# A change to a kernel

A Trainium2 kernel in raw Bass. Each change is traced through the code before it is run; then its result is given, and at the end why.

## The kernel

This version passes the check below. Parts that the changes do not touch are left out, as marked.

~~~python
from contextlib import ExitStack
import concourse.bass as bass
from concourse import mybir
F32 = mybir.dt.float32
F32R = mybir.dt.float32r
BF16 = mybir.dt.bfloat16
I32 = mybir.dt.int32
ALU = mybir.AluOpType
ACT = mybir.ActivationFunctionType
AX_X = mybir.AxisListType.X
P = 128
B, T, D = 4, 512, 128
NT = B * T // P
TPB = T // P
# ... lines 15 to 23 left out
        self.ident = self.sb("ident", [P, P])
        self.ident16 = self.sb("ident16", [P, P], BF16)
        self.eps = self.sb("eps", [P, 1])
        self.bank = [ctx.enter_context(nc.psum_tensor(f"bank{i}", [P, 512], F32)) for i in range(8)]
    def sb(self, name, shape, dt=F32, ctx=None):
        return (ctx or self.ctx).enter_context(self.nc.sbuf_tensor(name, shape, dt))
    def sem(self, name):
        s = self.nc.alloc_semaphore(name=name)
        self.own.append(s)
        return s
# ... lines 34 to 37 left out
class Link:
    def __init__(self, eng, sem, waited=None):
        self.eng, self.sem, self.n, self.base, self.waited = eng, sem, 0, 0, waited
    def __call__(self, ins):
# ... lines 42 to 44 left out
        if self.waited is not None:
            self.eng.sem_inc(self.waited, 1)
# ... lines 47 to 51 left out
def bcast(ap, *dims):
    return bass.AP(ap.tensor, ap.offset, [ap.ap[0], *dims])
class Norm:
# ... lines 55 to 66 left out
    def statistics(self, dve, link, src):
# ... lines 68 to 73 left out
        dve.tensor_scalar(self.vare[:], self.mv[:, :, 1], LN_EPS, None, ALU.add).then_inc(self.var_ready, 1)
# ... lines 75 to 88 left out
    def tensor(self, pe, src=None, ready=None):
        k = self.k
        src = k.xn if src is None else src
        ready = self.xn_ready if ready is None else ready
        for g in range(B):
            pe.wait_ge(ready, 4 * (g + 1))
# ... lines 95 to 97 left out
    def scalar_copy(self, act):
        k = self.k
        for g in range(B):
            act.wait_ge(self.turned, g + 1)
            act.activation(k.xnT[:, g * T:(g + 1) * T], k.bank[g][:], ACT.Copy).then_inc(self.xnT_ready, 1)
def layer_attention(k, tag, w_qkv, b_qkv, w_out, b_out, w1_rpe, b1_rpe, w2_rpe, b2_rpe):
# ... lines 104 to 115 left out
    NN, NR, NV = 4, 4, 12
# ... lines 117 to 121 left out
    with ExitStack() as ctx:
        def sb(name, shape, dt=F32):
            return k.sb(f"{tag}_{name}", shape, dt, ctx)
        def sem(name):
            return k.sem(f"{tag}_{name}")
# ... lines 127 to 156 left out
        waited, order, pool_order, act_order = sem("waited"), sem("order"), sem("pool_order"), sem("act_order")
# ... lines 158 to 185 left out
        def _(pool):
            k.clear_past()
            link = Link(pool, pool_order, waited)
# ... lines 189 to 194 left out
            pool.tensor_tensor(k.x[:], k.x[:], bcast(bout[:, 0:1], (0, NT), (1, D)), ALU.add).then_inc(x_ready, 1)
# ... lines 196 to 198 left out
            with pool.Fori(0, B - 1) as b:
# ... lines 200 to 208 left out
                pool.sem_inc(waited, 1)
# ... lines 210 to 214 left out
                pool.sem_inc(waited, 1)
                link(pool.tensor_copy(v1[:, :, :, 0:HD], v[:, bass.ds(b * TPB + TPB, TPB), :].rearrange("p j (h d) -> p j h d", d=HD)))
                pool.sem_inc(v1_ready, 1)
                link.end(2 * (2 * 3) + 1, B - 1)
        @block.scalar
        def _(act):
# ... lines 221 to 231 left out
            act.wait_ge(pool_order, 1)
# ... lines 233 to 237 left out
            with act.Fori(0, B) as b:
                def copy_parts(hp):
# ... lines 240 to 242 left out
                    act.activation(qkT[:, hp, :, :].rearrange("p s t -> p (s t)"), k.bank[6][:].bitcast(BF16), ACT.Copy).then_inc(parts_ready, 1)
                copy_parts(0)
                for step in range(U - GROUP + LEAVE + 1):
# ... lines 246 to 248 left out
                    if 0 <= u < U and u % 2 == 0:
                        act.wait_ge(prob_turned, b * U + u + 1 + NR)
                        act.wait_ge(mixed, b * H + u // TPB + 1)
                        act.activation(probT[:, u % NV, :], k.bank[2 + u % 2][:], ACT.Copy).then_inc(probT_ready[0], 1)
                    if step < U:
# ... lines 254 to 256 left out
                        act.activation(prob[:, u % NR, :], neg[:, u % NN, :], ACT.Exp, bias=nmax[:, u % NN, :], scale=-1.0).then_inc(exped, 1)
                    g = (step - LEAVE) // GROUP
                    if step >= LEAVE and (step - LEAVE) % GROUP == 0:
                        act.wait_ge(mixed, b * H + (g + 1) * GH + NV // TPB)
                        act.wait_ge(mix_back, b * NG + g + 1)
                        act.activation(mixT[:, g % 2, :, :].rearrange("p h t -> p (h t)"), k.bank[4 + g % 2][:], ACT.Copy).then_inc(mixT_ready, 1)
            for g in range(B):
                act.wait_ge(o_turned, g + 1)
                act.activation(oT[:, g * T:(g + 1) * T], k.bank[g][:], ACT.Copy).then_inc(oT_ready, 1)
        @block.vector
        def _(dve):
            link = Link(dve, order)
            for s, n in ((biased, 2), (exped, NN), (prob_turned, NR), (mixed, NV // TPB), (probT_ready[0], 1), (probT_ready[1], 1),
                         (mixT_ready, 2), (mix_back, 2), (o_ready, 1), (parts_ready, 1), (scored, 1)):
                dve.sem_inc(s, n)
# ... lines 272 to 292 left out
            for t in range(NT):
# ... lines 294 to 299 left out
                dve.tensor_tensor(qk[:, t, 1, :], ps[:, D:2 * D], bqkv[:, D:2 * D], ALU.add).then_inc(qkv_ready, 1)
                if t == TPB - 1:
                    split_first_batch()
            with dve.Fori(0, B) as b:
                link.start(b, NG)
                for step in range(U - GROUP + SCALE_O + 1):
# ... lines 306 to 310 left out
                    if step < U:
# ... lines 312 to 317 left out
                        dve.sem_inc(waited, 1)
                        key0 = bias[:, h, T - 1 + j * P:T + j * P]
                        keys_back = bcast(key0, (-1, T))
                        dve.tensor_tensor_reduce(out=neg[:, u % NN, :], in0=k.bank[u % 2][:], in1=keys_back,
                                                 scale=-1.0, scalar=3e38, op0=ALU.add, op1=ALU.min, accum_out=nmax[:, u % NN, :]).then_inc(biased, 1)
                    if step >= SCALE_O and (step - SCALE_O) % GROUP == 0:
                        g = (step - SCALE_O) // GROUP
                        dve.wait_ge(mix_back, b * NG + g + 3)
                        dve.sem_inc(waited, 1)
                        ov = k.bank[7][:].rearrange("p (h j d) -> p h j d", j=TPB, d=VW)
                        link(dve.reciprocal(rsum[:], ov[:, :, :, HD]))
                        dst = o[:, bass.ds(b * TPB, TPB), g * GH * HD:(g + 1) * GH * HD].rearrange("p j (h d) -> p h j d", d=HD)
                        dve.tensor_tensor(dst, ov[:, :, :, 0:HD], rsum[:].unsqueeze(3).to_broadcast([P, GH, TPB, HD]), ALU.mult).then_inc(o_ready, 1)
                link.end(NG, B)
            dve.wait_ge(x_ready, 1)
            for g in range(B):
                dve.wait_ge(projected, g + 1)
                xb = k.x[:, g * TPB:(g + 1) * TPB, :].rearrange("p j d -> p (j d)")
                dve.tensor_tensor(xb, xb, k.bank[4 + g][:], ALU.add).then_inc(added, 1)
        @block.tensor
        def _(pe):
            pe.wait_ge(act_order, 1)
# ... lines 340 to 350 left out
            with pe.Fori(0, B) as b:
# ... lines 352 to 361 left out
                for step in range(U - GROUP + BACK + 1):
# ... lines 363 to 373 left out
                    if 0 <= u < U:
                        h, c = u // TPB, u % TPB
                        g = h // GH
                        if c == 0:
# ... lines 378 to 381 left out
                            for ready in probT_ready:
                                pe.wait_ge(ready, b * (U // 2) + 2 * h + 3)
# ... lines 384 to 390 left out
                    if 0 <= u < U:
                        pe.wait_ge(exped, b * U + u + 1 + NN)
                        pe.wait_ge(probT_ready[u % 2], b * (U // 2) + u // 2 + 1)
                        for c in range(TPB):
                            last = pe.transpose(k.bank[2 + u % 2][:, c * P:(c + 1) * P], prob[:, u % NR, c * P:(c + 1) * P], k.ident[:])
                        last.then_inc(prob_turned, 1)
                    if step >= BACK and (step - BACK) % GROUP == 0:
# ... lines 398 to 400 left out
                        for i in range(GH):
                            last = pe.transpose(k.bank[7][:, i * P:(i + 1) * P], mixT[:, g % 2, i, :], k.ident[:])
                        last.then_inc(mix_back, 1)
            pe.wait_ge(o_ready, NG * B + 1)
            for g in range(B):
                for j in range(TPB):
                    last = pe.transpose(k.bank[g][:, j * P:(j + 1) * P], o[:, g * TPB + j, :], k.ident[:])
# ... lines 408 to 413 left out
def layer_moe_experts(k, tag, gate_w, w1, w2):
# ... lines 415 to 421 left out
    with ExitStack() as ctx:
        def sb(name, shape, dt=F32):
            return k.sb(f"{tag}_{name}", shape, dt, ctx)
        def sem(name):
            return k.sem(f"{tag}_{name}")
# ... lines 427 to 452 left out
        gate = sb("gate", [P, NT])
# ... lines 454 to 456 left out
        order, pool_order, number_made = sem("order"), sem("pool_order"), sem("number_made")
# ... lines 458 to 467 left out
        def _(sp):
            sp.dma_start(gw[:], gate_w).then_inc(loaded_gw, 16)
            sp.sem_inc(w_used, 2)
            with sp.Fori(0, E // 2) as i:
                for s in range(2):
                    sp.wait_ge(w_used, i * 2 + s + 1)
                    sp.dma_start(w1s[:, s, :], w1[bass.ds(i * 2 + s, 1), :, :].rearrange("e d f -> d (e f)")).then_inc(loaded_w[s], 16)
                    sp.dma_start(w2s[:, s, :, :], w2[bass.ds(i * 2 + s, 1), :, :].rearrange("e (t p) d -> p (e t) d", p=P))\
                        .then_inc(loaded_w[s], 16)
        @block.gpsimd
        def _(pool):
# ... lines 479 to 482 left out
            pool.sem_inc(pick_used, 2)
# ... lines 484 to 487 left out
            with pool.Fori(0, E // 2) as i:
                for s in range(2):
                    pool.wait_ge(pick_used, i * 2 + s + 1)
                    pool.tensor_copy(own[:, s, :], slots[:, bass.ds(i * 2 + s, 1), :].rearrange("p e j -> p (e j)")).then_inc(own_ready, 1)
                    pool.wait_ge(own_ready, i * 2 + s + 1)
                    pool.sem_inc(own_seen, 1)
# ... lines 494 to 498 left out
        def _(act):
# ... lines 500 to 502 left out
            act.activation(xpart[:, 0, :, :], k.xn[:], ACT.Copy).then_inc(part_made, 1)
            act.wait_ge(shifted, 1)
            act.activation(probs[:], probs[:], ACT.Exp).then_inc(exped, 1)
            for i in range(2):
                act.wait_ge(part_taken, i + 1)
                act.activation(xpart[:, i + 1, :, :], left[:], ACT.Copy).then_inc(part_made, 1)
            act.activation(table[:], k.eps[:], ACT.Gelu)
            with act.Fori(0, E // 2) as i:
                for s in range(2):
# ... lines 512 to 514 left out
                    act.activation(xin[:], k.bank[0][:], ACT.Copy).then_inc(xin_copied, 1)
# ... lines 516 to 521 left out
        def _(dve):
            link = Link(dve, order)
            dve.sem_inc(gelu_done, 2)
            dve.sem_inc(out_added, B)
            dve.sem_inc(h_ready, 1)
            dve.sem_inc(y_done, 1)
            dve.sem_inc(y_ready, 1)
            dve.sem_inc(place_ready, 2)
# ... lines 530 to 535 left out
            dve.tensor_tensor(probs[:], logits, bcast(lmax[:, 0:1], (1, NT), (0, E)), ALU.subtract).then_inc(shifted, 1)
            dve.wait_ge(exped, 1)
            link(dve.tensor_reduce(psum_e[:], probs[:], AX_X, ALU.add))
            link(dve.reciprocal(prec[:], psum_e[:]))
            link(dve.tensor_tensor(probs[:], probs[:], bcast(prec[:, 0:1], (1, NT), (0, E)), ALU.mult))
# ... lines 541 to 549 left out
            link(dve.tensor_tensor_scan(count[:], ones[:], chosen[:], 0.0, ALU.mult, ALU.add))
            link(dve.tensor_tensor(slot[:], count[:], chosen[:], ALU.mult))
            dve.tensor_scalar(slot[:], slot[:], -1.0, None, ALU.add).then_inc(slot_ready, 1)
# ... lines 553 to 555 left out
            with dve.Fori(0, E // 2) as i:
                for s in range(2):
                    e = i * 2 + s
                    dve.tensor_copy(gate[:], gates[:, bass.ds(e, 1), :].rearrange("p e j -> p (e j)")).then_inc(gate_ready, 1)
# ... lines 560 to 565 left out
                    for n in range(B):
                        dve.wait_ge(out_ready, e * B + n + 1)
                        for j in range(TPB):
                            t = n * TPB + j
                            last = dve.scalar_tensor_tensor(k.x[:, t, :], k.bank[OUT_BANKS[n]][:, j * D:(j + 1) * D], gate[:, t:t + 1],
                                                            k.x[:, t, :], ALU.mult, ALU.add)
# ... lines 572 to 574 left out
        def _(pe):
            norm.tensor(pe)
            pe.wait_ge(loaded_gw, 16)
            pe.transpose(k.bank[4][:, 0:E], gw[:], k.ident[0:E, 0:E]).then_inc(gwT_turned, 1)
# ... lines 579 to 587 left out
            for j in range(TPB):
                last = pe.transpose(k.bank[6][0:R, j * P:(j + 1) * P], probs[:, j * B:(j + 1) * B, :].rearrange("p n e -> p (n e)"), k.ident[:])
            last.then_inc(rows_turned, 1)
            pe.wait_ge(slot_ready, 1)
            for j in range(TPB):
                last = pe.transpose(k.bank[7][:, j * R:(j + 1) * R], slot[:, j * P:(j + 1) * P], k.ident[0:R, 0:R])
# ... lines 594 to 611 left out
            def expert(i, s, more):
# ... lines 613 to 623 left out
                pe.sem_inc(pick_used, 1)
# ... lines 625 to 635 left out
                pe.sem_inc(w_used, 1)
# ... lines 637 to 648 left out
            with pe.Fori(0, E // 2 - 1) as i:
# ... lines 650 to 653 left out
def layer_linear_attention(k, tag, Wq, Wk, Wv, Wo, bo, gamma, beta):
    nc = k.nc
    with ExitStack() as ctx:
        def sb(name, shape, dt=F32):
            return k.sb(f"{tag}_{name}", shape, dt, ctx)
        def sem(name):
            return k.sem(f"{tag}_{name}")
# ... lines 661 to 684 left out
        order, pool_order = sem("order"), sem("pool_order")
# ... lines 686 to 698 left out
        def _(pool):
# ... lines 700 to 702 left out
            pool.tensor_tensor(xb[:], k.xn[:], bcast(bov[:, 0:1], (0, NT), (1, D)), ALU.add).then_inc(pool_order, 1)
            pool.tensor_tensor(k.x[:], k.x[:], bcast(bet[:, 0:1], (0, NT), (1, D)), ALU.add).then_inc(pool_order, 1)
        @block.scalar
        def _(act):
            norm.scalar_sqrt(act)
            norm.scalar_copy(act)
            for t in range(NT):
                act.wait_ge(qmax_ready, t + 1)
                act.wait_ge(v_ready, t + 1)
                act.activation(qe[:, t, :], k.bank[4 + t % 2][:, 0:D], ACT.Exp, bias=nqmax[:, t:t + 1], accum_out=qsum[:, t:t + 1]).then_inc(qe_ready, 1)
            for b in range(B):
                act.wait_ge(kmax_ready, b + 1)
                act.activation(keT[:, b, :], k.bank[6 + b % 2][:], ACT.Exp, bias=nkmax[:, b:b + 1], accum_out=ksum[:, b:b + 1]).then_inc(ke_ready, 1)
            for b in range(B):
                act.wait_ge(q_turned, b + 1)
                act.activation(qeT[:, b, :], k.bank[2 + b % 2][:], ACT.Copy).then_inc(qT_copied, 1)
            norm2.scalar_sqrt(act)
        @block.vector
        def _(dve):
            link = Link(dve, order)
# ... lines 723 to 744 left out
            dve.wait_ge(pool_order, 2)
            for t in range(NT):
                dve.wait_ge(out_done, t // TPB + 1)
                last = dve.scalar_tensor_tensor(r[:, t, :], k.bank[6 + (t // TPB) % 2][:, (t % TPB) * D:(t % TPB + 1) * D], rq[:, t:t + 1], xb[:, t, :],
                                                ALU.mult, ALU.add)
# ... lines 750 to 758 left out
            link(dve.tensor_tensor(r[:], r[:], bcast(gam[:, 0:1], (0, NT), (1, D)), ALU.mult))
            dve.tensor_tensor(k.x[:], k.x[:], r[:], ALU.add)
        @block.tensor
        def _(pe):
# ... lines 763 to 774 left out
            for b in range(B):
# ... lines 776 to 778 left out
                for j in range(TPB):
                    last = pe.transpose(k.bank[2 + b % 2][:, j * P:(j + 1) * P], qe[:, b * TPB + j, :], k.ident[:])
                last.then_inc(q_turned, 1)
            for b in range(B):
# ... lines 783 to 785 left out
                for j in range(TPB):
                    last = pe.transpose(k.bank[b % 2][:, j * P:(j + 1) * P], keT[:, b, j * P:(j + 1) * P], k.ident[:])
# ... lines 788 to 803 left out
                for j in range(TPB):
                    last = pe.matmul(k.bank[6 + b % 2][:, j * D:(j + 1) * D], qeT[:, b, j * P:(j + 1) * P], cw[:, b, :], start=True, stop=True)
                last.then_inc(out_done, 1)
def layer_scan(k, tag, w_in, conv_w, conv_b, w_xproj, w_dt, b_dt, A_log, Dskip, w_out, ln_g, ln_b):
    nc = k.nc
    DI, N = A_log.shape
    TAPS = conv_w.shape[2]
# ... lines 811 to 817 stand in the diff
        def sem(name):
            return k.sem(f"{tag}_{name}")
        norm = Norm(k, tag, ctx)
        norm2 = Norm(k, f"{tag}2", ctx)
        win = sb("win", [D, 2 * DI])
        cw = sb("cw", [P, C, TAPS])
        cols = sb("cols", [P, 3, C])
        lngb = sb("lngb", [D, 2])
        wx3 = sb("wx3", [P, C, 3, 2 * N])
        wdt = sb("wdt", [P, C, DI])
        wout = sb("wout", [P, C, D])
        A = sb("A", [P, C, N])
        z2 = sb("z2", [P, NT, D])
        xp = sb("xp", [P, C, B, TAPS - 1 + T])
        xc = sb("xc", [P, C, B, T])
        zs = sb("zs", [P, C, B, T])
        dt_ = sb("dt", [P, C, B, T])
        dtx = sb("dtx", [P, C, B, T])
        t1 = sb("t1", [3 * 2 * N, T], BF16)
        t2 = sb("t2", [3 * 2 * N, T], BF16)
        r1 = sb("r1", [3 * 2 * N, T])
        r2 = sb("r2", [3 * 2 * N, T])
# ... lines 840 to 855 stand in the diff
        block = ctx.enter_context(nc.Block())
        @block.sync
        def _(sp):
            sp.dma_start(win[:], w_in).then_inc(loaded_w, 16)
            sp.dma_start(cw[:], conv_w.rearrange("(c p) a k -> p c (a k)", p=P)).then_inc(loaded_w, 16)
            for i, v in enumerate((conv_b, b_dt, Dskip)):
                sp.dma_start(cols[:, i, :], v.rearrange("(c p) -> p c", p=P), allow_slow_non_contiguous=True).then_inc(loaded_w, 16)
            sp.dma_start(A[:], A_log.rearrange("(c p) n -> p c n", p=P)).then_inc(loaded_w, 16)
            for r in range(3):
                sp.dma_start(wx3[:, :, r, :], w_xproj.rearrange("(c p) n -> p c n", p=P)).then_inc(loaded_w, 16)
# ... lines 866 to 870 left out
        def _(pool):
            k.clear_past()
            link = Link(pool, pool_order)
            link(pool.memset(xp[:, :, :, 0:TAPS - 1], 0.0))
            link(pool.memset(spread[:], 0.0))
            for part in range(3):
                link(pool.affine_select(out=spread[:], in_=spread[:], compare_op=ALU.not_equal, fill=1.0, base=-2 * N * part,
# ... lines 878 to 891 stand in the diff
            norm.scalar_sqrt(act)
            norm2.scalar_sqrt(act)
            act.wait_ge(loaded_w, 16 * (NW + 1))
            for g in range(B):
                act.wait_ge(norm2.turned, g + 1)
                act.activation(k.xnT[:, g * T:(g + 1) * T], k.bank[g][:], ACT.Identity, bias=lngb[:, 1:2], scale=lngb[:, 0:1])\
                   .then_inc(norm2.xnT_ready, 1)
            def silu(b):
                for c in range(C):
                    act.wait_ge(conv_ready, b * C + c + 1)
                    act.activation(xc[:, c, b, :], xc[:, c, b, :], ACT.Silu).then_inc(xc_ready, 1)
            act.wait_ge(pool_order, 1)
            for b in range(B):
                for m in range(2 * C):
# ... lines 906 to 908 left out
                    if m < C:
                        act.activation(xp[:, m, b, TAPS - 1:], bank[:], ACT.Copy).then_inc(xz_copied, 1)
# ... lines 911 to 915 left out
            for b in range(B):
                for c in range(C):
                    i = b * C + c
                    act.wait_ge(dt_done, i + 1)
                    link(act.activation(dtx[:, c, b, :], k.bank[i % 4][:], ACT.Abs, bias=cols[:, 1, c:c + 1]))
                    act.activation(dtx[:, c, b, :], dtx[:, c, b, :], ACT.Exp, scale=-1.0).then_inc(dt_ready, 1)
            act.wait_ge(dt_ready, C * B)
            for c in range(C):
# ... lines 924 to 947 stand in the diff
            dve.wait_ge(norm2.std_ready, 1)
            link(dve.reciprocal(norm2.rstd[:], norm2.std[:]))
            for t in range(NT):
                dve.tensor_scalar(z2[:, t, :], k.xn[:, t, :], norm2.mv[:, t, 0:1], norm2.rstd[:, t:t + 1],
                                  ALU.subtract, ALU.mult).then_inc(z2_ready, 1)
            dve.wait_ge(loaded_w, 16 * (NW + 1))
            dve.wait_ge(pool_order, 1)
            for b in range(B):
                for c in range(C):
                    dve.wait_ge(xz_copied, b * 2 * C + c + 1)
                    link(dve.tensor_scalar(xc[:, c, b, :], xp[:, c, b, 0:T], cw[:, c, 0:1], cols[:, 0, c:c + 1], ALU.mult, ALU.add))
                    for j in range(1, TAPS):
                        last = dve.scalar_tensor_tensor(xc[:, c, b, :], xp[:, c, b, j:j + T], cw[:, c, j:j + 1], xc[:, c, b, :], ALU.mult, ALU.add)
# ... lines 961 to 963 left out
            for b in range(B):
                dve.wait_ge(bc_done, b + 1)
                if b:
                    dve.wait_ge(bc_ready, b)
                ps = k.bank[4 + b][0:3 * 2 * N, :]
                G = 2 * N
# ... lines 970 to 973 left out
                dve.tensor_copy(bc[0:G, b, :], t1[0:G, :])
                dve.tensor_copy(bc[G:2 * G, b, :], t2[G:2 * G, :])
                dve.tensor_copy(bc[2 * G:3 * G, b, :], r2[2 * G:3 * G, :]).then_inc(bc_ready, 1)
                for c in range(C):
                    i = b * C + c
                    dve.wait_ge(dt_done, i + 1)
                    dve.wait_ge(dt_ready, i + 1)
                    dve.tensor_scalar(dt_[:, c, b, :], k.bank[i % 4][:], cols[:, 1, c:c + 1], 0.0, ALU.add, ALU.max).then_inc(gated, 1)
            dve.wait_ge(gated, C * B)
            for c in range(C):
                dve.wait_ge(soft_ready, c + 1)
                link(dve.tensor_tensor(dt_[:, c, :, :], dt_[:, c, :, :], dtx[:, c, :, :], ALU.add))
                dve.tensor_tensor(dtx[:, c, :, :], dt_[:, c, :, :], xc[:, c, :, :], ALU.mult).then_inc(dtx_ready, 1)
# ... lines 987 to 1015 stand in the diff
                xv = k.x[:, g * TPB:(g + 1) * TPB, :].rearrange("p j d -> p (j d)")
                dve.tensor_tensor(xv, xv, k.bank[4 + g % 4][:], ALU.add).then_inc(added, 1)
        @block.tensor
        def _(pe):
            norm2.tensor(pe, z2, z2_ready)
            pe.wait_ge(loaded_w, 16 * (NW + 1))
            for b in range(B):
# ... lines 1023 to 1029 left out
            for b in range(B):
                pe.wait_ge(xc_ready, (b + 1) * C)
                for c in range(C):
                    last = pe.matmul(k.bank[4 + b][0:3 * 2 * N, :], wx3[:, c, :, :].rearrange("p r n -> p (r n)"), xc[:, c, b, :], start=(c == 0), stop=(c == C - 1))
                last.then_inc(bc_done, 1)
                for m in range(C):
                    i = b * C + m
                    if i >= 4:
                        pe.wait_ge(gated, i - 3)
# ... lines 1039 to 1075 stand in the diff
                    t = g * TPB + j
                    for c in range(C):
                        last = pe.matmul(k.bank[4 + g % 4][:, j * D:(j + 1) * D], zs[:, c, g, j * P:(j + 1) * P], wout[:, c, :], start=(c == 0), stop=(c == C - 1))
                last.then_inc(out_done, 1)
def layer_moe_tokens(k, tag, gate_weight, gate_bias, w_gate, w_up, w_down, s_gate, s_up, s_down, a_gate, a_up, a_down):
    nc = k.nc
    E, I = w_gate.shape[0], w_gate.shape[2]
# ... lines 1083 to 1086 left out
    ET, AT = E * I // P, L * AI // P
# ... lines 1088 to 1093 left out
    with ExitStack() as ctx:
        def sb(name, shape, dt=F32):
            return k.sb(f"{tag}_{name}", shape, dt, ctx)
        def sem(name):
            return k.sem(f"{tag}_{name}")
# ... lines 1099 to 1136 left out
        spread = sb("spread", [P, (ET + AT) * P], BF16)
# ... lines 1138 to 1140 left out
        gated = k.xn[:, 2 * TPB:4 * TPB, :].rearrange("p (s j) d -> p s (j d)", s=2)
# ... lines 1142 to 1145 left out
        order, spread_made = sem("order"), sem("spread_made")
# ... lines 1147 to 1167 left out
        def _(pool):
# ... lines 1169 to 1173 left out
            link(pool.memset(spread[:], 0.0))
            for part in range(3):
                v = spread[:, 0:ET * P].rearrange("r (e i) -> r e i", i=I)
                link(pool.affine_select(out=v, in_=v, compare_op=ALU.not_equal, fill=1.0, base=-E * part,
                                        pattern=[[-1, E], [0, I]], channel_multiplier=1))
            v = spread[:, ET * P:].rearrange("r (e i) -> r e i", i=AI)
# ... lines 1180 to 1195 left out
        def _(act):
            norm.scalar_sqrt(act)
            for g in range(B):
                act.wait_ge(norm.turned, g + 1)
                act.activation(k.xnT[:, g * T:(g + 1) * T], k.bank[g][:], ACT.Copy).then_inc(norm.xnT_ready, 1)
                act.activation(x_high[:, g * T:(g + 1) * T], k.bank[g][:], ACT.Copy).then_inc(x_high_ready, 1)
            act.wait_ge(logits_ready, 1)
            act.activation(score[:].rearrange("p j e -> p (j e)"), k.bank[5][:], ACT.Sigmoid).then_inc(score_ready, 1)
            for n in range(EARLY * B):
# ... lines 1205 to 1207 left out
                act.activation(up_e[:, i, c * T:(c + 1) * T], k.bank[2 + n % 2][:], ACT.Copy).then_inc(early_kept, 1)
            for g in range(2):
                act.wait_ge(stack_turned, g + 1)
                act.activation(stackT[:, g * 1024:(g + 1) * 1024], k.bank[6 + g][0:STK, :].bitcast(BF16), ACT.Copy)\
                   .then_inc(stackT_ready, 1)
            with act.Fori(0, B) as c:
# ... lines 1214 to 1218 left out
        def _(dve):
            link = Link(dve, order)
            dve.sem_inc(hidden_ready, 2)
            dve.sem_inc(down_done, 2)
            dve.sem_inc(acc_used, 1)
# ... lines 1224 to 1232 left out
            link(dve.tensor_tensor(sc[:], score[:], bcast(gb[:, 0:1], (0, NT), (1, E)), ALU.add))
# ... lines 1234 to 1246 left out
            link(dve.tensor_tensor(gs[:].rearrange("p j g -> p (j g)"), top1[:], top2[:], ALU.add))
# ... lines 1248 to 1252 left out
            for n, (a, b) in enumerate(pairs):
                link(dve.tensor_tensor(wins[:, :, a], wins[:, :, a], duel[:, n, :], ALU.add))
                link(dve.scalar_tensor_tensor(wins[:, :, b], duel[:, n, :], -1.0, wins[:, :, b], ALU.mult, ALU.add))
            for g in range(NG):
                last = dve.tensor_scalar(gmask[:, :, g], wins[:, :, g], float(g), 2.0, ALU.add, ALU.is_ge)
            link(last)
            emask = bcast(gmask[:, 0, 0:1], (1, NT * NG), (0, GE))
            link(dve.tensor_scalar(low[:].rearrange("p j (g e) -> p (j g) e", e=GE), emask, -LOW, LOW, ALU.mult, ALU.add))
            link(dve.tensor_tensor(masked[:].rearrange("p j (g e) -> p (j g) e", e=GE), g8, emask, ALU.mult))
            link(dve.tensor_tensor(masked[:], masked[:], low[:], ALU.add))
# ... lines 1263 to 1276 left out
            dve.tensor_tensor(stack[:, :, 3 * E:], work1[:, :, 0::2], work1[:, :, 1::2], ALU.add)
            link(dve.tensor_tensor(cw[:], work[:], score[:], ALU.mult))
            link(dve.tensor_reduce(total[:], cw[:], AX_X, ALU.add))
            link(dve.tensor_scalar(total[:], total[:], 1e-20, None, ALU.add))
            link(dve.reciprocal(rtotal[:], total[:]))
            link(dve.scalar_tensor_tensor(cw[:], cw[:], SCALE, bcast(rtotal[:, 0:1], (1, NT), (0, E)), ALU.mult, ALU.mult))
# ... lines 1283 to 1288 left out
            with dve.Fori(0, B) as c:
                link.start(c, TILES - 1)
                for t in range(TILES):
# ... lines 1292 to 1295 left out
                    else:
                        sl, up = silu_e[:, t - LATE, bass.ds(c * T, T)], up_e[:, t - LATE, bass.ds(c * T, T)]
# ... lines 1298 to 1303 left out
                    link(dve.scalar_tensor_tensor(gated[:, t % 2, :], sl, 1.0 if t < ET else ALPHA, up, ALU.mult, ALU.mult))
                    dve.tensor_tensor(hidden[:, t % 2, :], gated[:, t % 2, :], wt, ALU.mult).then_inc(hidden_ready, 1)
                dve.wait_ge(down_done, (c + 1) * TILES + 2)
                xc = k.x[:].rearrange("p j d -> p (j d)")[:, bass.ds(c * T, T)]
                dve.tensor_tensor(xc, xc, k.bank[6][:], ALU.add).then_inc(acc_used, 1)
                link.end(TILES - 1, B)
        @block.tensor
        def _(pe):
            def gate_up(bank, high, low, t, c):
                w, x = slice(t * P, (t + 1) * P), bass.ds(c * T, T)
# ... lines 1314 to 1318 left out
            pe.transpose(k.bank[4][:, 0:E], gw[:], k.ident[0:E, 0:E]).then_inc(gwT_turned, 1)
# ... lines 1320 to 1342 left out
            with pe.Fori(0, B) as c:
                wc = stackT[:, bass.ds(c * T, T)]
                def products(t):
# ... lines 1346 to 1352 left out
                    spread_t = pe.matmul(k.bank[4 + t % 2][:], spread[0:STK, t * P:(t + 1) * P], wc, start=True, stop=True)
# ... lines 1354 to 1357 left out
                def down(t):
# ... lines 1359 to 1361 left out
                    for j in range(TPB):
                        last = pe.matmul(k.bank[6][:, j * D:(j + 1) * D], hidden[:, t % 2, j * P:(j + 1) * P],
                                         wd[:, t, :], start=(t == 0 and j == 0), stop=(t == TILES - 1), skip_group_check=True)
# ... lines 1365 to 1370 left out
def layer_delta(k, tag, Wq, Wk, Wv, Wb, conv_q, conv_k, conv_v, g, Wo):
# ... lines 1372 to 1378 left out
    with ExitStack() as ctx:
        def sb(name, shape, dt=F32):
            return k.sb(f"{tag}_{name}", shape, dt, ctx)
        def sem(name):
            return k.sem(f"{tag}_{name}")
# ... lines 1384 to 1420 left out
        order, pool_order = sem("order"), sem("pool_order")
# ... lines 1422 to 1447 left out
        def _(pool):
            k.clear_past()
            link = Link(pool, pool_order)
# ... lines 1451 to 1471 left out
            link(pool.tensor_scalar(ident2[:], k.ident[:], 2.0, None, ALU.mult))
            for l in range(LEVELS):
                for b in range(B):
# ... lines 1475 to 1479 left out
                    pool.tensor_tensor(cT[:, b, :].rearrange("p (j i) -> p j i", i=P), aT[:, b, :].rearrange("p (j i) -> p j i", i=P),
                                       bcast(masks[:, l, 0:1], (0, TPB), (1, P)), ALU.mult).then_inc(cT_ready, 1)
        @block.scalar
        def _(act):
# ... lines 1484 to 1492 left out
            act.wait_ge(pool_order, 1)
            for b in range(B):
                for i in range(3):
                    n = b * 3 + i
                    act.wait_ge(in_done, n + 1)
                    act.activation(xp[:, i, b, TAPS - 1:], k.bank[4 + n % 4][:], ACT.Copy).then_inc(in_copied, 1)
# ... lines 1499 to 1507 left out
            for n in range(2 * B):
                act.wait_ge(n_turned, n + 1)
                dst = (kbn, vbn)[n // B]
                act.activation(dst[:, (n % B) * TPB:(n % B + 1) * TPB, :].rearrange("p j d -> p (j d)"), k.bank[n % 2][:], ACT.Copy).then_inc(n_ready, 1)
            for l in range(1, LEVELS):
                for b in range(B):
# ... lines 1514 to 1516 left out
                    act.activation(xx[:, b, :], k.bank[b % 2][:], ACT.Copy).then_inc(x_ready, 1)
            for b in range(B):
                act.wait_ge(wu_done, b + 1)
                act.activation(wT[:, b, :], k.bank[b % 2][:], ACT.Copy).then_inc(w_copied, 1)
# ... lines 1521 to 1524 left out
            act.activation(root[:, 0, :], k.bank[0][:], ACT.Sqrt, scale=1.0 / HD, bias=k.eps[:, 0:1]).then_inc(oroot_ready, 1)
        @block.vector
        def _(dve):
            link = Link(dve, order)
            norm.vector(dve, link)
            dve.wait_ge(loaded_w, 16 * NW)
            dve.tensor_copy(wbr[:], bcast(wb[:, 0:1], (1, H), (0, HD))).then_inc(wbr_ready, 1)
            for b in range(B):
                for i in range(3):
                    dve.wait_ge(in_copied, b * 3 + i + 1)
                    link(dve.tensor_scalar(s3[:, i, b, :], xp[:, i, b, 0:T], cw[:, i, 0:1], None, ALU.mult))
                    for j in range(1, TAPS):
                        last = dve.scalar_tensor_tensor(s3[:, i, b, :], xp[:, i, b, j:j + T], cw[:, i, j:j + 1], s3[:, i, b, :], ALU.mult, ALU.add)
# ... lines 1538 to 1602 left out
            for b in range(B):
                ov = o[:, b, :].rearrange("p (n c) -> p n c", c=CH)
                link(dve.tensor_tensor(ov, s3[:, 0, b, :].rearrange("p (n c) -> p n c", c=CH), bcast(sd[:, b, 0:1], (1, NCH), (0, CH)), ALU.mult))
                dve.tensor_tensor(ov[:, :, 0:B], ov[:, :, 0:B], u0[:, b, :, :], ALU.add).then_inc(o_ready, 1)
# ... lines 1607 to 1617 left out
        def _(pe):
# ... lines 1619 to 1630 left out
            pe.wait_ge(pool_order, 2 + 3 + 1 + B)
# ... lines 1632 to 1792 left out
~~~

## The check

Each version is built for the chip and then run in the instruction-level simulator with its race detector on. The run must end, and the outputs must be finite and agree with the reference within bounds. A version can fail by a data race, a semaphore race, a deadlock, NaN or inf, wrong values, a read of memory that it has not written, or a refusal by the build. The simulator fills memory that was never written with NaN and refuses most reads of bytes that still belong to an earlier tile. The race detector takes semaphore waits and drains, with what follows from them, as order. Queue order serves between TensorE's matmuls and transposes, except in the row-tile case below; on another engine it does not order a compute instruction's write after an earlier compute instruction's read, whatever the distance. It also counts as data races, when nothing orders them, two engines on one PSUM bank and 32-partition quadrant, reads included; two matmuls from different row tiles of one tiling mode into one bank and quadrant; and two Pool instructions in which different Q7 cores both read or both write the same 16 partitions, the cores being counted from each operand's start partition. A wait on an engine's compute instruction covers its earlier compute instructions. Most reads of SBUF or PSUM bytes last written under another tensor's name are refused, padding included.

## Change 1, to the kernel above

~~~diff
--- before.py
+++ after.py
@@ -811,7 +811,8 @@
     C = DI // P
     G2 = 4 // C
     UN = G2 * C
-    Q, QB = N * UN, N * G2
+    Q = N * UN
+    UNITS = (B // G2) * Q
     with ExitStack() as ctx:
         def sb(name, shape, dt=F32):
             return k.sb(f"{tag}_{name}", shape, dt, ctx)
@@ -840,16 +841,19 @@
         bc = sb("bc", [3 * 2 * N, B, T], BF16)
         spread = sb("spread", [3 * 2 * N, 2 * N, P], BF16)
         keep = sb("keep", [P, B, T])
-        bsb = sb("bsb", [P, B, T])
-        push = sb("push", [P, B, T])
+        bT = sb("bT", [P, NT, N])
+        dtxT = sb("dtxT", [P, NT, C, P])
+        diag = sb("diag", [P, 2, G2 * TPB, P])
         h = sb("h", [P, B, T])
         hc = sb("hc", [P, B, T])
         loaded_w = sem("loaded_w")
-        order, pool_order, act_order, waited = sem("order"), sem("pool_order"), sem("act_order"), sem("waited")
+        order, pool_order, act_order = sem("order"), sem("pool_order"), sem("act_order")
         z2_ready, xz_done, xz_copied, conv_ready, xc_ready = sem("z2_ready"), sem("xz_done"), sem("xz_copied"), sem("conv_ready"), sem("xc_ready")
         bc_done, bc_ready, dt_done, dt_ready, soft_ready = sem("bc_done"), sem("bc_ready"), sem("dt_done"), sem("dt_ready"), sem("soft_ready")
         dtx_ready, skip_ready = sem("dtx_ready"), sem("skip_ready")
-        b_done, b_copied, c_done, push_ready, keep_ready = sem("b_done"), sem("b_copied"), sem("c_done"), sem("push_ready"), sem("keep_ready")
+        bT_done, bT_ready, dtx_turned, diag_ready, pushed = sem("bT_done"), sem("bT_ready"), sem("dtx_turned"), sem("diag_ready"), sem("pushed")
+        dtxT_ready = [sem("dtxT_by_act"), sem("dtxT_by_dve")]
+        c_done, keep_ready = sem("c_done"), sem("keep_ready")
         scanned, hc_ready, summed, gated = sem("scanned"), sem("hc_ready"), sem("summed"), sem("gated")
         out_done, added, x_ready = sem("out_done"), sem("added"), sem("x_ready")
         NW = 12
@@ -878,14 +882,13 @@
                                         pattern=[[-1, 2 * N], [0, P]], channel_multiplier=1))
             pool.wait_ge(norm.xn_ready, NT)
             pool.tensor_tensor(k.x[:], k.x[:], k.xn[:], ALU.add).then_inc(x_ready, 1)
-            pool.wait_ge(dtx_ready, C)
-            for g in range(B // G2):
-                with pool.Fori(0, N) as n:
-                    for i in range(UN):
-                        q = g * Q + n * UN + i
-                        pool.wait_ge(b_copied, g * QB + n * G2 + i // C + 1 + G2)
-                        pool.wait_ge(scanned, q + 1)
-                        pool.tensor_tensor(push[:, i, :], dtx[:, i % C, g * G2 + i // C, :], bsb[:, i // C, :], ALU.mult).then_inc(push_ready, 1)
+            pool.wait_ge(bT_ready, 1)
+            for m in range(UNITS // UN):
+                g, n = m // N, m % N
+                if m >= 2:
+                    pool.wait_ge(pushed, (m - 1) * UN)
+                column = bT[:, g * G2 * TPB:(g + 1) * G2 * TPB, n].unsqueeze(2).to_broadcast([P, G2 * TPB, P])
+                pool.tensor_tensor(diag[:, m % 2, :, :], bcast(k.ident[:, 0:1], (0, G2 * TPB), (1, P)), column, ALU.mult).then_inc(diag_ready, 1)
         @block.scalar
         def _(act):
             link = Link(act, act_order)
@@ -924,24 +927,20 @@
                 act.activation(dtx[:, c, :, :], dtx[:, c, :, :], ACT.Ln, bias=1.0).then_inc(soft_ready, 1)
             link(act.activation(A[:].rearrange("p c n -> p (c n)"), A[:].rearrange("p c n -> p (c n)"), ACT.Exp))
             link(act.activation(A[:].rearrange("p c n -> p (c n)"), A[:].rearrange("p c n -> p (c n)"), ACT.Copy, scale=-1.0))
-            act.wait_ge(dtx_ready, C)
-            for g in range(B // G2):
-                with act.Fori(0, N) as n:
-                    for i in range(UN):
-                        q = g * Q + n * UN + i
-                        bb, c = i // C, i % C
-                        if c == 0:
-                            act.wait_ge(b_done, g * QB + n * G2 + bb + 1)
-                            act.wait_ge(push_ready, q + C)
-                            act.activation(bsb[:, bb, :], k.bank[4 + bb][:], ACT.Copy).then_inc(b_copied, 1)
-                        act.wait_ge(scanned, q + 1)
-                        act.sem_inc(waited, 1)
-                        act.activation(keep[:, i, :], dt_[:, c, g * G2 + bb, :], ACT.Exp, scale=A[:, c, bass.ds(n, 1)]).then_inc(keep_ready, 1)
+            act.wait_ge(bT_done, 1)
+            act.activation(bT[:].rearrange("p t n -> p (t n)"), k.bank[4][:, 0:NT * N], ACT.Copy).then_inc(bT_ready, 1)
+            for b in range(B):
+                act.wait_ge(dtx_turned, b * C + 1)
+                act.activation(dtxT[:, b * TPB:(b + 1) * TPB, 0, :], k.bank[b * C][:].rearrange("p (j d) -> p j d", d=P), ACT.Copy)\
+                   .then_inc(dtxT_ready[0], 1)
+            for q in range(UNITS):
+                g, n, i = q // Q, q % Q // UN, q % UN
+                if q >= UN:
+                    act.wait_ge(scanned, q - UN + 1)
+                act.activation(keep[:, i, :], dt_[:, i % C, g * G2 + i // C, :], ACT.Exp, scale=A[:, i % C, n:n + 1]).then_inc(keep_ready, 1)
         @block.vector
         def _(dve):
             link = Link(dve, order)
-            for s, m in ((scanned, UN), (summed, UN), (b_copied, G2), (hc_ready, UN), (push_ready, UN)):
-                dve.sem_inc(s, m)
             norm.vector(dve, link)
             dve.wait_ge(norm.xn_ready, NT)
             norm2.statistics(dve, link, k.xn)
@@ -987,29 +986,36 @@
             dve.wait_ge(dtx_ready, C)
             for c in range(C):
                 dve.tensor_scalar(xc[:, c, :, :], xc[:, c, :, :], cols[:, 2, c:c + 1], None, ALU.mult).then_inc(skip_ready, 1)
-            for g in range(B // G2):
-                with dve.Fori(0, N) as n:
-                    def scan(i):
-                        q = g * Q + n * UN + i
-                        dve.wait_ge(keep_ready, q + 1)
-                        dve.wait_ge(push_ready, q + 1 + UN)
-                        dve.wait_ge(hc_ready, q + 1)
-                        dve.tensor_tensor_scan(h[:, i, :], keep[:, i, :], push[:, i, :], 0.0, ALU.mult, ALU.add).then_inc(scanned, 1)
-                    def weigh(i):
-                        q = g * Q + n * UN + i
-                        dve.wait_ge(scanned, q + 1 + UN)
-                        dve.wait_ge(c_done, g * QB + n * G2 + i // C + 1)
-                        dve.wait_ge(summed, q + 1)
-                        dve.tensor_tensor(hc[:, i, :], h[:, i, :], k.bank[6 + i // C][:], ALU.mult).then_inc(hc_ready, 1)
-                    scan(0)
-                    for i in range(1, UN):
-                        scan(i)
-                        weigh(i - 1)
-                    weigh(UN - 1)
-                dve.wait_ge(summed, (g + 1) * Q + UN)
+            for b in range(B):
+                dve.wait_ge(dtx_turned, b * C + 2)
+                dve.tensor_copy(dtxT[:, b * TPB:(b + 1) * TPB, 1, :], k.bank[b * C + 1][:].rearrange("p (j d) -> p j d", d=P)).then_inc(dtxT_ready[1], 1)
+            def scan(q):
+                i = q % UN
+                dve.wait_ge(keep_ready, q + 1)
+                dve.wait_ge(pushed, q + 1)
+                if q >= UN:
+                    dve.wait_ge(hc_ready, q - UN + 1)
+                dve.tensor_tensor_scan(h[:, i, :], keep[:, i, :], k.bank[4 + q % 2][:], 0.0, ALU.mult, ALU.add).then_inc(scanned, 1)
+            def weigh(q):
+                i = q % UN
+                dve.wait_ge(scanned, q + 1)
+                dve.wait_ge(c_done, q // C + 1)
+                if q >= UN:
+                    dve.wait_ge(summed, q - UN + 1)
+                dve.tensor_tensor(hc[:, i, :], h[:, i, :], k.bank[6 + i // C][:], ALU.mult).then_inc(hc_ready, 1)
+            def gate(g):
+                dve.wait_ge(summed, (g + 1) * Q)
                 for i in range(UN):
                     c, b = i % C, g * G2 + i // C
                     dve.tensor_tensor(zs[:, c, b, :], zs[:, c, b, :], k.bank[i][:], ALU.mult).then_inc(gated, 1)
+            for q in range(UNITS):
+                scan(q)
+                if q % Q == 1 and q > Q:
+                    gate(q // Q - 1)
+                if q:
+                    weigh(q - 1)
+            weigh(UNITS - 1)
+            gate(B // G2 - 1)
             dve.wait_ge(x_ready, 1)
             for g in range(B):
                 dve.wait_ge(out_done, g + 1)
@@ -1039,37 +1045,60 @@
                     for c in range(C):
                         last = pe.matmul(k.bank[i % 4][:], wdt[:, c, m * P:(m + 1) * P], xc[:, c, b, :], start=(c == 0), stop=(c == C - 1))
                     last.then_inc(dt_done, 1)
+            pe.wait_ge(bc_ready, B)
+            for t in range(NT):
+                b, j = t // TPB, t % TPB
+                for c in range(C):
+                    last = pe.matmul(k.bank[4][:, t * N:(t + 1) * N], xc[:, c, b, j * P:(j + 1) * P], wx3[:, c, 0, 0:N], start=(c == 0), stop=(c == C - 1))
+            last.then_inc(bT_done, 1)
+            pe.wait_ge(gated, C * B)
+            pe.wait_ge(dtx_ready, C)
+            pe.wait_ge(bT_ready, 1)
+            for b in range(B):
+                for c in range(C):
+                    for j in range(TPB):
+                        last = pe.transpose(k.bank[b * C + c][:, j * P:(j + 1) * P], dtx[:, c, b, j * P:(j + 1) * P], k.ident[:])
+                    last.then_inc(dtx_turned, 1)
             pe.wait_ge(pool_order, 5)
-            pe.wait_ge(bc_ready, B)
             pe.wait_ge(skip_ready, C)
-            for g in range(B // G2):
-                pe.wait_ge(gated, C * B + g * UN)
-                def spread_b(n, bb):
-                    pe.wait_ge(b_copied, g * QB + n * G2 + bb + 1)
-                    sel = spread[:, bass.ds(n, 1), :].rearrange("r n p -> r (n p)")
-                    pe.matmul(k.bank[4 + bb][:], sel, bc[:, g * G2 + bb, :], start=True, stop=True).then_inc(b_done, 1)
-                def spread_c(n, bb):
-                    pe.wait_ge(hc_ready, g * Q + n * UN + (bb + 1) * C)
-                    sel = spread[:, bass.ds(n + N, 1), :].rearrange("r n p -> r (n p)")
-                    pe.matmul(k.bank[6 + bb][:], sel, bc[:, g * G2 + bb, :], start=True, stop=True).then_inc(c_done, 1)
-                def accumulate(n, i):
-                    pe.wait_ge(hc_ready, g * Q + n * UN + i + 1 + UN)
-                    pe.matmul(k.bank[i][:], k.ident[:], hc[:, i, :], start=False, stop=False, skip_group_check=True).then_inc(summed, 1)
-                for bb in range(G2):
-                    spread_b(0, bb)
-                for bb in range(G2):
-                    spread_c(0, bb)
-                for i in range(UN):
-                    pe.matmul(k.bank[i][:], k.ident[:], xc[:, i % C, g * G2 + i // C, :], start=True, stop=False, skip_group_check=True)
-                with pe.Fori(0, N - 1) as n:
+            for ready in dtxT_ready:
+                pe.wait_ge(ready, B)
+            def push(q):
+                g, i = q // Q, q % UN
+                if i == 0:
+                    pe.wait_ge(diag_ready, q // UN + 1)
+                if q >= 2:
+                    pe.wait_ge(scanned, q - 1)
+                for j in range(TPB):
+                    t = (g * G2 + i // C) * TPB + j
+                    last = pe.matmul(k.bank[4 + q % 2][:, j * P:(j + 1) * P], dtxT[:, t, i % C, :], diag[:, q // UN % 2, i // C * TPB + j, :],
+                                     start=True, stop=True)
+                last.then_inc(pushed, 1)
+            def spread_c(r):
+                m, bb = r // G2, r % G2
+                g, n = m // N, m % N
+                if r >= G2:
+                    pe.wait_ge(hc_ready, (r - G2 + 1) * C)
+                pe.matmul(k.bank[6 + bb][:], spread[:, N + n, :], bc[:, g * G2 + bb, :], start=True, stop=True).then_inc(c_done, 1)
+            def accumulate(q):
+                pe.wait_ge(hc_ready, q + 1)
+                pe.matmul(k.bank[q % UN][:], k.ident[:], hc[:, q % UN, :], start=False, stop=False, skip_group_check=True).then_inc(summed, 1)
+            push(0)
+            push(1)
+            for r in range(G2):
+                spread_c(r)
+            for q in range(UNITS):
+                if q + 2 < UNITS:
+                    push(q + 2)
+                if q % Q == 0:
+                    g = q // Q
+                    if g:
+                        pe.wait_ge(gated, C * B + g * UN)
                     for i in range(UN):
-                        if i % C == 0:
-                            spread_b(n + 1, i // C)
-                        if i % C == C - 1:
-                            spread_c(n + 1, i // C)
-                        accumulate(n, i)
-                for i in range(UN):
-                    accumulate(N - 1, i)
+                        pe.matmul(k.bank[i][:], k.ident[:], xc[:, i % C, g * G2 + i // C, :], start=True, stop=False, skip_group_check=True)
+                if q % C == C - 1 and q // C + G2 < UNITS // C:
+                    spread_c(q // C + G2)
+                accumulate(q)
             pe.wait_ge(gated, C * B + C * B)
             for g in range(B):
                 for j in range(TPB):
~~~

### Trace

Step 1. The hunks in order.
- Hunk 1: `QB` goes; `UNITS = (B // G2) * Q` comes.
- Hunk 2: buffers `bsb` and `push` become `bT`, `dtxT`, `diag`. Semaphores `waited`, `b_done`, `b_copied`, `push_ready` go; `bT_done`, `bT_ready`, `dtx_turned`, `diag_ready`, `pushed`, `dtxT_ready[0..1]` come.
- Hunk 3 (Pool): the push product becomes a write of `diag` slot `m % 2`.
- Hunk 4 (Scalar): copies bank 4 to `bT`, even banks to `dtxT[..., 0, :]`, then an unrolled `keep` loop. `act.wait_ge(dtx_ready, C)` goes. On Vector the initial increments go.
- Hunk 5 (Vector): copies odd banks to `dtxT[..., 1, :]`; scans from banks 4 and 5; weighs from banks 6 and 7; gates from banks 0 to 3.
- Hunk 6 (Tensor): B matmuls into bank 4, transposes of `dtx` into `k.bank[b * C + c]`, push matmuls, C spreads and accumulation, unrolled.

Step 2. Sizes. `dtxT[..., 0, :]` and `[..., 1, :]` imply C = 2, so G2 = 2, UN = 4, and the transposes use banks 0 to 7. N is not printed; 16 serves as an example (3 * 2N = 96 partitions). Then Q = 64 and UNITS = 128. Removed are 16 KiB per partition; added are 1 + 16 + 8 KiB, so growth is about 9 KiB. The full total cannot be formed from the printed lines.

Step 3. Are the new operands legal and written first? `bT` gets 16 * 16 = 256 columns of bank 4, a legal width. Pool reads `k.ident` and `bT`, both SBUF, and writes SBUF, so it touches no PSUM. The scan takes `keep` from SBUF and one tensor from PSUM, within the one-PSUM-input rule of the Trainium skill's PSUM page. Each B group runs c = 0 then c = 1 before the next t starts. A later `start=True` clears bits of the bank but leaves the finished columns' data. Bank 4's old contents were read by Vector before `bc_ready`, and `pe.wait_ge(bc_ready, B)` closes that.

Step 4. Does the new B product read the right `xc`? Tensor runs `pe.matmul(k.bank[4][:, t * N:(t + 1) * N], xc[:, c, b, j * P:(j + 1) * P], wx3[:, c, 0, 0:N], ...)`. It needs the SiLU output, before the skip scale. Vector later overwrites `xc` in place: `dve.tensor_scalar(xc[:, c, :, :], xc[:, c, :, :], cols[:, 2, c:c + 1], None, ALU.mult).then_inc(skip_ready, 1)`. In the old code the unscaled readers on Tensor were the bc and dt products. Vector waited for both through `bc_done` and `dt_done`. The new reader stands after the last dt matmul.

Step 5. What orders Vector's write after those reads? The only increment attached to them is `last.then_inc(bT_done, 1)`, and only Scalar waits on it. Going back from Vector's write: `dve.wait_ge(dtx_ready, C)` is met by Vector's own multiplications. Those wait `soft_ready`, incremented by Scalar's Ln. Scalar's `act.wait_ge(bT_done, 1)` comes after the Ln and the two `A` activations, so `soft_ready` carries nothing of the B matmuls.

Vector's `dt_done` wait reaches 8 at the last dt matmul. A wait covers earlier Tensor instructions, and all 16 * 2 B matmuls are later. `gated` up to C * B is Vector's own count. Vector's first wait dependent on the new matmuls is `dve.wait_ge(dtx_turned, b * C + 2)`, placed after the skip loop.

Step 6. Could an omitted line supply the order? `bT_done` and `bT_ready` are created by this diff, so any wait on them would have to appear in it. No older semaphore is incremented by Tensor between the B matmuls and Vector's write with a Vector wait upon it. The overlap is real: c = 0 and c = 1 of every batch are read and rewritten. Tensor reads and Vector writes of the same SBUF bytes are therefore unordered. The matmuls may well finish early in time, since the Ln chain is long, but that is timing, not order. This is a data race on `xc`.

Step 7. The other removed wait: Scalar no longer waits on `dtx_ready` before reading `dt_` for `keep`. It waits `dtx_turned`, whose transposes follow `pe.wait_ge(dtx_ready, C)`, so the `dt_` additions are covered through Tensor.

Step 8. Bank reuse. Transposes into banks 0 to 3 follow `pe.wait_ge(gated, C * B)`; Vector's gated reads waited `dt_ready`, so Scalar's Abs reads are covered too. The transpose into bank 4 (b = 2, c = 0) follows `bT_ready`. Pushes and accumulation start only after both `dtxT_ready` reach 4. Push q waits `scanned >= q - 1`, which is scan q - 2 in the same bank: push(2) needs 1, push(65) needs 64.

Step 9. Rings. Pool at m = 2 waits `pushed >= 4`, the four pushes that read slot 0; at m = 31 it waits 120, the pushes through m = 29. `keep`, `h` and `hc` reuse wait on `scanned`, `hc_ready` and `summed` at q - 3, which is unit q - 4 finished.

Step 10. Deadlock at the group change. At q = 65 Vector scans, then `gate(0)` needs `summed >= 64`. Weigh(63) ran at q = 64, and Tensor's trip 63 passes push(65) with `scanned` 64 and spread 33 with `hc_ready` 64, then accumulates 63. Tensor trip 64 issues push(66) after scan 64, then waits `gated` 12, which `gate(0)` supplies. The tail runs weigh(127), accumulate(127), `gate(1)`. No cycle appears.

Step 11. Weighing. The arithmetic, PSUM banks and rings hold as printed. The unordered pair on `xc` exists on every schedule, because the detector judges by semaphores rather than by elapsed time. The forecast is a data race: the B matmuls' reads of `xc` against Vector's in-place skip scale, with `bT_done` never reaching Vector beforehand.

Verdict before the run: it fails with a data race (chance of passing: 4 in 100).

### Result

The version failed with a data race.

~~~text
RaceCondition: Single-core race (core 0)
WRITE(le_xc) without proper synchronization with prior op READ(le_xc) which is PE instruction #4533, but this WRITE is only synchronized with PE instructions through #4532.
Prior Instruction I-7442 :  PE Matmult wait:S[le_bc_ready]>=4 out=[dt.float32@bank4_set:[[512, 128], [1, 16]]] in=[dt.float32@le_wx3_set:[[192, 128], [1, 16]], dt.float32@le_xc_set:[[4096, 128], [1, 128]]] start_tensor_calc=True stop_tensor_calc=False tile_size=(128, 128) tile_position=(0, 0) 
Current Instruction I-6308 : DVE TensorScalarPtr wait:S[le_dtx_ready]>=2 out=[dt.float32@le_xc_set:[[4096, 128], [1, 2048]]] in=[dt.float32@le_xc_set:[[4096, 128], [1, 2048]], dt.float32@le_cols_set+4:[[6, 128], [1, 1]]] op0=AluOpType.mult reverse0=False op1=AluOpType.bypass reverse1=False apply_transpose=False is_tensor_scalar_addr=False is_scalar_tensor_tensor=False is_tensor_tensor_scan=False negate_second_output=False  update:S[le_skip_ready]++1
~~~

## Trying a fix

Steps 5 and 6 found it. The message pairs PE #4533, the first B matmul (`le_xc` offset 0, 16 columns of bank 4), with Vector's `skip_ready` write, synchronized only through #4532. Vector needs `bT_done` before the skip loop; no other printed rewrite shows the slip.

~~~diff
--- before.py
+++ after.py
@@ -985,4 +985,5 @@
                 dve.tensor_tensor(dtx[:, c, :, :], dt_[:, c, :, :], xc[:, c, :, :], ALU.mult).then_inc(dtx_ready, 1)
             dve.wait_ge(dtx_ready, C)
+            dve.wait_ge(bT_done, 1)
             for c in range(C):
                 dve.tensor_scalar(xc[:, c, :, :], xc[:, c, :, :], cols[:, 2, c:c + 1], None, ALU.mult).then_inc(skip_ready, 1)
~~~

`bT_done` sits on the last B matmul, so waiting for it covers all 32 reads of `xc` before either skip scale. Those matmuls need `bc_ready` at B, which Vector has already supplied, and no later Vector work, so no cycle forms. The semaphore has one increment and no space is added. The remaining risk is a second fault in the scan rings or in left-out lines; the printed counts and bank handovers hold. Chance of passing: 87 in 100.

The patched version passed the check.

The pass confirms that waiting for `bT_done` removes the reported pair and that the added wait closes no cycle; the patched version was not run on a chip. The patch cures the fault. It gives up only the freedom of the skip scale to run beside the B matmuls, which was the fault itself, and keeps the whole change. The wait could also stand at the head of the skip loop's body, before each scale.

## Why change 1 failed

The deciding rule is the check's: a write must follow an earlier read on another engine through waits or drains.

In the kernel before the change, the bc and dt matmuls were TensorE's last readers of unscaled `xc`, covered by Vector's waits on `bc_done` and `dt_done`.

The Trainium skill's architecture page calls unsynchronised concurrent access to the same memory a real hazard. Whether Vector would overtake the matmuls on a chip was not tried.

The trace in hindsight. The forecast was right, and step 5 decided it. The message's row length of 192 for `wx3` is C * 3 * 2N, which with C = 2 makes N 16, as step 2 assumed for its example. Step 3's remark that Vector read bank 4's old contents before `bc_ready` rests partly on left-out lines, since the reads of `ps` are not printed. The bank, ring and group-change counts of steps 8 to 10 recount correctly. The patched version's pass fits them, since the patch adds only one wait. No second fault was named.

To carry over. When a change adds a late compute reader of a buffer that another engine later overwrites, check that the overwriting engine waits, directly or through a chain, on a semaphore raised by that new read or by a later compute instruction of its engine, or that an explicit drain of the reader's engine, with what follows from it, orders the two. The wait that covered the earlier readers stops short of it.
